# A change to a kernel

A Trainium2 kernel in raw Bass. Each change is traced through the code before it is run; then its result is given, and at the end why.

## The inputs

From the reference program:

~~~python
kernel_name = 'mk_metaformer_d2_conv_nhwc512_r4_d45907'
~~~

The reference program's inputs, by name, type and shape:

~~~text
x: float32 [8, 24, 24, 128]
L0_conv_wq_w: float32 [16, 128]
L0_conv_wq_b: float32 [16]
L0_conv_wk_w: float32 [16, 128]
L0_conv_wk_b: float32 [16]
L0_conv_wv_w: float32 [16, 128]
L0_conv_wv_b: float32 [16]
L0_conv_out_w: float32 [128, 16]
L0_conv_out_b: float32 [128]
L0_conv_w_bias_table: float32 [24, 24]
L0_ffn_router: float32 [128, 8]
L0_ffn_shared_gate: float32 [128, 64]
L0_ffn_shared_up: float32 [128, 64]
L0_ffn_shared_down: float32 [64, 128]
L0_ffn_W_gate: float32 [8, 128, 64]
L0_ffn_W_up: float32 [8, 128, 64]
L0_ffn_W_down: float32 [8, 64, 128]
L1_conv_Wq: float32 [128, 16]
L1_conv_Wk: float32 [128, 16]
L1_conv_Wv: float32 [128, 128]
L1_conv_gamma: float32 [1]
L1_ffn_switch_w: float32 [16, 128]
L1_ffn_switch_b: float32 [16]
L1_ffn_expert_w: float32 [16, 128, 128]
L1_ffn_expert_b: float32 [16, 128]
~~~

## The kernel

This version passes the check below. Parts that the changes do not touch are left out, as marked.

~~~python
from contextlib import ExitStack
import concourse.bass as bass
from concourse import mybir
F32 = mybir.dt.float32
F32R = mybir.dt.float32r
BF16 = mybir.dt.bfloat16
I32 = mybir.dt.int32
ALU = mybir.AluOpType
ACT = mybir.ActivationFunctionType
AX = mybir.AxisListType
B, S, C = 8, 24, 128
SS = S * S
# ... lines 13 to 46 left out
def metaformer_kernel(nc, A, out):
    ctx = ExitStack()
    with ctx:
# ... lines 50 to 322 left out
        after = N + 4 * NT * E2
# ... lines 324 to 644 left out
        with nc.Block() as block:
# ... lines 646 to 798 left out
            @block.vector
            def _(dve):
                d = Steps(dve, t_ok)
                def residual(i, p):
                    dve.wait_ge(zt[p], i + 1)
                    at = bass.ds(6 * i + 3 * p, 3)
                    nc.vector.tensor_tensor(R[:, at, :], R[:, at, :], bank[7][:, :CH].rearrange("p (t c) -> p t c", c=C),
                                            ALU.add).then_inc(R_ok, 1)
                def trip(i, first, then=None):
                    for u in range(UB):
                        q, n = use(i, u)
                        k = u % NB2
                        r = rows(k)
                        dve.wait_ge(s_ok[q], n + 1)
                        if k < NB2 - 1:
                            if k == 0:
                                dve.wait_ge(cb_in[u // NB2], 32 * (i + 1))
                            d.did(nc.vector.tensor_tensor(t4[q][:], cb[u // NB2][:, k, :], s4[q][:], ALU.mult))
                            d.wait()
                            dve.wait_ge(u_ps[q], UPS * i + sum(v % 2 == q and v % NB2 < NB2 - 1 for v in range(u + 1)))
                            dve.wait_ge(dn[q], n)
                            nc.vector.tensor_tensor(h4[q][:], bank[2 + q][:, :CH], t4[q][:],
                                                    ALU.mult).then_inc(h_ok[q], 1)
                        else:
                            dve.wait_ge(dn[q], n)
                            nc.vector.tensor_tensor(h4[q][:r], bank[q][r:2 * r, :CH], s4[q][:r],
                                                    ALU.mult).then_inc(h_ok[q], 1)
                        if u == 2 and not first:
                            residual(i - 1, 1)
                        if u == NB2 + 2:
                            residual(i, 0)
                        if then is not None:
                            then(u)
                def ahead(u):
                    if u < 6:
                        g = u // 3
                        for t in range(3 * (u % 3), 3 * (u % 3) + 3):
                            ins = nc.vector.bn_stats(st[g][:, t, :], R[:, GT * g + t, :])
                        if u % 3 == 2:
                            norm_moments(f, ins, GT, g, P, EPS_C, var5)
                    elif u < 9:
                        if u == 6:
                            dve.wait_ge(rs5, 1)
                        for t in range(3 * (u - 6), 3 * (u - 6) + 3):
                            ins = nc.vector.tensor_scalar(xn[0][:, t, :], R[:, t, :], sm[0][:, 4, t:t + 1],
                                                          rstd[0][:, t:t + 1], ALU.subtract, ALU.mult)
                        if u == 8:
                            ins.then_inc(xn5, 1)
                def first_image(u):
                    if u in (1, 3):
                        c = u // 2
                        dve.wait_ge(t_hi, c + 1)
                        at = slice(c * CH, (c + 1) * CH)
                        nc.vector.tensor_tensor(lT[:, at], bank[4][:, :CH], hT[:, at].bitcast(F32),
                                                ALU.subtract).then_inc(t_lo, 1)
                    elif u in (4, 5, 6):
                        if u == 4:
                            dve.wait_ge(rs5, 2)
                        for t in range(3 * (u - 4), 3 * (u - 4) + 3):
                            ins = nc.vector.tensor_scalar(xn[1][:, t, :], R[:, GT + t, :], sm[1][:, 4, t:t + 1],
                                                          rstd[1][:, t:t + 1], ALU.subtract, ALU.mult)
                        if u == 6:
                            ins.then_inc(xn5, 1)
                    elif u == NB2 + 2:
                        dve.wait_ge(sh_ok, 1)
                        nc.vector.scalar_tensor_tensor(
                            sQK[0][:].rearrange("r (h n) -> r h n", h=2), halves(psum[2]), konst[:, K_SGN + 1:K_SGN + 2],
                            sH[0][:].bitcast(F32).rearrange("r (h n) -> r h n", h=2),
                            ALU.mult, ALU.subtract).then_inc(st_ok, 1)
                f = Steps(dve, dve5)
                trip(0, True)
                with dve.Fori(1, TRIPS - 2) as i:
                    d.enter(i - 1, UPT)
                    trip(i, False)
                d.leave(TRIPS - 3)
                trip(TRIPS - 2, False, ahead)
                trip(TRIPS - 1, False, first_image)
                residual(TRIPS - 1, 1)
        local.close()
        GN = GT * P
# ... lines 879 to 885 stand in the diff
        local = ExitStack()
        ctx.callback(local.close)
        rs = [lsb(f"rs{p}", [P, NB_SS]) for p in range(2)]
        nmr = [lsb(f"nmr{p}", [P, GT]) for p in range(2)]
        tri = lsb("tri", [P, P], BF16)
        ones = lsb("ones", [P, P], BF16)
        oh = [lsb(f"oh{p}", [P, GT, E1], BF16) for p in range(2)]
        lg = [lsb(f"lg{p}", [P, GT, E1]) for p in range(2)]
        lx = [lsb(f"lx{p}", [P, GT, E1]) for p in range(2)]
        w1 = [lsb(f"w1_{p}", [P, GT, E1]) for p in range(2)]
        cm = [lsb(f"cm{p}", [P, 8, GT]) for p in range(2)]
        sidx = [lsb(f"sidx{p}", [P, GT], I32) for p in range(2)]
        var6, rs6, xn6 = (late_sem(n) for n in "var6 rs6 xn6".split())
        no_max = late_sem("no_max")
        v_ps, v_ok, e_ps, mx_ok, mT, mH, mL, et_ps, pt_ok, pv, o_ok, k6 = (
            late_sem(n) for n in "v_ps v_ok e_ps mx_ok mT mH mL et_ps pt_ok pv o_ok k6".split())
        l_tr, l_xt, l_ps, lg_ok, d6, ex6, oh6, cnt6, cr6, sx6, rr5, r6 = (
            late_sem(n) for n in "l_tr l_xt l_ps lg_ok d6 ex6 oh6 cnt6 cr6 sx6 rr5 r6".split())
        sc6 = late_sems("sc6")
        early.close()
        NBANK = 4
        BEHIND = 5
        DENSE_AT, WT_AT = ((1, 2, 3), (5, 6, 7)), (0, 4, 1)
        TR_AT, YE_AT = (0, 4, 1, 2), (3, 5, 6, 7)
        ROUTED = NG - 1
        DENSE = tuple(range(GT * ROUTED, NT))
        NXE, NYE = 9, 6
        xe = [lsb(f"xe{e}", [SR, 3, C]) for e in range(NXE)]
        fetched = [xn[0][:], xn[1][:], wide0[:, GT * C:2 * GT * C].rearrange("p (t c) -> p t c", c=C)]
        xeT = [wide0[:, 2 * GT * C + q * CH:2 * GT * C + (q + 1) * CH] for q in range(NBANK)]
        spare = wide0[:SR, 2 * GT * C + NBANK * CH:]
        ye = [spare[:, e * CH:(e + 1) * CH].rearrange("p (t c) -> p t c", c=C) for e in range(NYE)]
        dense_w = lsb("dense_w", [P, GT, E1])
        drop_w = lsb("drop_w", [P, GT])
        wT = lsb("wT", [E1, GT * P])
        xT3 = [xTf[0], xTf[1], lsb("xT3", [P, CH])]
        in7, st7 = late_sems("in7", E1), late_sems("st7", NYE)
        tr7, xt7, ym7, ye7 = (late_sem(n) for n in "tr7 xt7 ym7 ye7".split())
        dw9, wt9, wc9, q9, s9, b9 = (late_sem(n) for n in "dw9 wt9 wc9 q9 s9 b9".split())
        NPART = NT // 3
        ga8 = late_sems("ga8", ROUTED * 3)
        r8, d8o, o8 = late_sem("r8"), late_sem("d8o"), late_sem("o8")
        rows_in = slots[0:SLOTS, :].rearrange("(e p t) c -> e p t c", e=E1, t=3)
        rows_out = slots[SLOTS + N:, :].rearrange("(e p t) c -> e p t c", e=E1, t=3)
        out_t = out.rearrange("b h w c -> (b h w) c").rearrange("(t p) c -> p t c", p=P)
        def i_blocks(n):
            g, odd = n // 2, n % 2
            if not odd:
                return [(k * P, m, GT * g + k, 0) for k, (_, m) in enumerate(JB)]
            return [(0, P // 2, GT * g + NB_SS - 1, P // 2)] + [
                ((k + 1) * P, P, GT * g + NB_SS + k, 0) for k in range(NB_SS - 1)]
        def tiles(g):
            return slice(GT * g, GT * (g + 1))
        def ahead(n):
            g, chunks = ((n + 3) // 2, (0, 1)) if n % 2 else ((n + 2) // 2, (2,))
            return (g, chunks) if 0 <= g < NG else (None, ())
        def behind(n, lag):
            g = (n - lag) // 2
            return g if (n - lag) % 2 == 0 and 0 <= g < NG else None
        def xn_buffer(g):
            return xn[g % 2] if g < NG - 1 else wide0[:, :GT * C].rearrange("p (t c) -> p t c", c=C)
        def l_bank(g, c):
            return bank[0] if c == 2 and 2 * g + 5 > B else bank[4 + c % 2]
        def router_in(g, c):
            return xT3[c] if g == ROUTED else xTf[(3 * g + c) % 2]
        def e_pair(n, k):
            return 1 if n else 1 - k % 2
        def per_expert(c):
            return c.unsqueeze(2).to_broadcast([P, GT, E1])
        with nc.Block() as block:
            @block.gpsimd
            def _(pool):
                for g in range(BEFORE, NG):
                    p = g % 2
                    pool.wait_ge(var5, g + 1)
                    pool.wait_ge(xn5, g - 1)
                    norm_rstd(GT, p, P, rs5)
                    pool.wait_ge(rs5, g + 1)
                    pool.wait_ge(t_ps, 3 * (g - 1))
                    for t in range(GT):
# ... lines 966 to 987 left out
                scatter(1, range(0, SPLIT))
                rstd6(3)
                scatter(1, range(SPLIT, GT))
# ... lines 991 to 1035 left out
            def _(dve):
# ... lines 1037 to 1099 left out
                                                  ALU.mult))
                    r.wait()
                    r.did(nc.vector.tensor_reduce(c[:, 1], w1[p][:], AX.X, ALU.max))
                    r.wait()
                    nc.vector.tensor_tensor(oh[p][:], w1[p][:], per_expert(c[:, 1]), ALU.is_equal).then_inc(oh6, 1)
                def route_slot(g):
                    p = g % 2
                    c = cm[p]
                    dve.wait_ge(oh6, g + 1)
                    r.did(nc.vector.tensor_tensor(w1[p][:], oh[p][:],
                                                  konst[:, K_EB:K_EB + E1].unsqueeze(1).to_broadcast([P, GT, E1]),
                                                  ALU.mult))
                    r.wait()
                    r.did(nc.vector.tensor_reduce(c[:, 2], w1[p][:], AX.X, ALU.add))
                def place_counts(g):
                    p = g % 2
                    dve.wait_ge(cnt6, g + 1)
                    if g:
                        dve.wait_ge(cr6, g)
                    r.did(nc.vector.tensor_tensor(lg[p][:], bank[4][:, :GT * E1].rearrange("p (t e) -> p t e", e=E1),
                                                  carry[:, p].unsqueeze(1).to_broadcast([P, GT, E1]), ALU.add))
                    nc.vector.tensor_tensor(carry[:, 1 - p], bank[4][:, GT * E1:(GT + 1) * E1], carry[:, p],
                                            ALU.add).then_inc(cr6, 1)
                def place_sums(g):
                    p = g % 2
                    c = cm[p]
                    r.wait()
                    r.did(nc.vector.tensor_tensor(w1[p][:], lg[p][:], oh[p][:], ALU.mult))
                    dve.wait_ge(ex6, g + 1)
                    r.did(nc.vector.tensor_reduce(c[:, 3], lx[p][:], AX.X, ALU.add))
                    r.wait()
                    r.did(nc.vector.tensor_reduce(c[:, 4], w1[p][:], AX.X, ALU.add))
                    r.did(nc.vector.reciprocal(prob[:, tiles(g)], c[:, 3]))
                def place_index(g):
                    p = g % 2
                    c = cm[p]
                    r.wait()
                    r.did(nc.vector.tensor_scalar(c[:, 5], c[:, 4], float(CAP), None, ALU.is_le))
                    if g == ROUTED:
                        r.wait()
                        r.did(nc.vector.tensor_tensor(c[:, 6], c[:, 5], prob[:, tiles(g)], ALU.mult))
                        r.wait()
                        nc.vector.tensor_tensor(dense_w[:], oh[p][:], per_expert(c[:, 6]), ALU.mult).then_inc(dw9, 1)
                        nc.vector.tensor_tensor(drop_w[:], prob[:, tiles(g)], c[:, 6], ALU.subtract).then_inc(dw9, 1)
                        return
                    r.did(nc.vector.scalar_tensor_tensor(c[:, 6], c[:, 4], -1.0, c[:, 2], ALU.add, ALU.add))
                    r.wait()
                    trash = konst[:, K_N:K_N + NT][:, tiles(g)]
                    r.did(nc.vector.tensor_tensor(c[:, 6], c[:, 6], trash, ALU.subtract))
                    r.wait()
                    r.did(nc.vector.tensor_tensor(c[:, 6], c[:, 6], c[:, 5], ALU.mult))
                    r.wait()
                    r.did(nc.vector.tensor_tensor(c[:, 6], c[:, 6], trash, ALU.add))
                    r.wait()
                    if g >= 2:
                        dve.wait_ge(sc6[p], 16 * GT * (g // 2))
                    nc.vector.tensor_copy(sidx[p][:], c[:, 6]).then_inc(sx6, 1)
                    r.did(nc.vector.scalar_tensor_tensor(gidx[:, tiles(g)], c[:, 5], float(SLOTS + N), c[:, 6],
                                                         ALU.mult, ALU.add))
                d.base = BEFORE * NORM_STEPS
                nc.vector.tensor_copy(tri[:], konst[:, K_TRI:K_TRI + P]).then_inc(k6, 1)
                nc.vector.tensor_copy(ones[:], konst[:, K_ONE:K_ONE + P]).then_inc(k6, 1)
                for n in range(-2, LAST):
                    stats = n + 2 if n in (0, 1) else behind(n, 3)
                    for k in range(NB_SS):
                        if 0 <= n + 1 < B:
                            maximum(n + 1, k)
                        if k == 0 and 0 < n + 2 < B:
                            stack(n + 2)
                        if stats is not None and k < 3:
                            if k == 0 and n not in (0, 1):
                                dve.wait_ge(o_ok, NB_SS * 2 * (stats + 1))
                            if k == 0 and n in (0, 1):
                                dve.wait_ge(xn5, stats - 1)
                            elif k == 0 and stats >= 2:
                                dve.wait_ge(xn6, 3 * (stats - 1))
                            elif k == 0:
                                dve.wait_ge(xn5, stats + 3)
                            for t in range(3 * k, 3 * k + 3):
                                ins = nc.vector.bn_stats(st[stats % 2][:, t, :], R[:, GT * stats + t, :])
                        if k == 2 and behind(n, 5) is not None:
                            add_bias(behind(n, 5), 0)
                            add_bias(behind(n, 5), 1)
                        if k == 3 and 0 <= n - 1 < B:
# ... lines 1184 to 1190 stand in the diff
                                     var5 if n in (0, 1) else var6, mean=0.5 if n in (0, 1) else -0.5)
                    if n == -2:
# ... lines 1193 to 1199 stand in the diff
                        add_bias(behind(n, 5), 2)
                    if n > -2:
                        low_halves(n)
                    if 0 <= n - 1 < B:
                        attended(n - 1, (3, 4))
                def combine(part):
                    dve.wait_ge(ga8[part], 16 * 3)
                    for t in range(3 * part, 3 * part + 3):
                        ins = nc.vector.scalar_tensor_tensor(R[:, t, :], fetched[t // GT][:, t % GT, :], prob[:, t:t + 1],
                                                             R[:, t, :], ALU.mult, ALU.add)
                    ins.then_inc(r8, 1)
                count = 0
                def add_to(t, of, weight):
                    nonlocal count
                    if count >= 3:
                        dve.wait_ge(s9, count - 2)
                    at = R[:, GT * ROUTED + t, :]
                    nc.vector.scalar_tensor_tensor(at, of, weight, at, ALU.mult, ALU.add).then_inc(s9, 1)
                    count += 1
                def experts7():
                    for e in range(E1):
                        dve.wait_ge(ym7, e + 1)
                        if e >= NYE:
                            dve.wait_ge(st7[e % NYE], 16 * (e // NYE))
                        nc.vector.tensor_tensor(ye[e % NYE], bank[YE_AT[e % NBANK]][:SR, :CH].rearrange("p (t c) -> p t c", c=C),
                                                eb[:SR, e:e + 1, :].to_broadcast([SR, 3, C]), ALU.add).then_inc(ye7, 1)
                dve.wait_ge(dw9, 2)
                for step in range(12):
                    c, quad = divmod(step, 4)
                    if quad == 0:
                        for t in range(3 * c, 3 * c + 3):
                            add_to(t, xn_buffer(ROUTED)[:, t, :], drop_w[:, t:t + 1])
                    dve.wait_ge(q9, step + 1)
                    for e in range(4):
                        for t in range(3 * c, 3 * c + 3):
                            add_to(t, bank[DENSE_AT[step % 2][t % 3]][:, e * C:(e + 1) * C],
                                   dense_w[:, t, 4 * quad + e:4 * quad + e + 1])
                    if step == 3:
                        experts7()
                    if quad == 3:
                        dve.wait_ge(b9, c + 1)
                        dve.wait_ge(s9, count)
                        at = slice(GT * ROUTED + 3 * c, GT * ROUTED + 3 * c + 3)
                        nc.vector.tensor_tensor(R[:, at, :], R[:, at, :],
                                                bank[WT_AT[c % 2]][:, :CH].rearrange("p (t c) -> p t c", c=C),
                                                ALU.add).then_inc(d8o, 1)
                    if step >= BEHIND:
                        combine(step - BEHIND)
                for part in range(12 - BEHIND, ROUTED * 3):
                    combine(part)
            @block.scalar
            def _(act):
                def high_halves(n):
                    g, chunks = ahead(n)
                    for c in chunks:
                        act.wait_ge(t_ps, 3 * g + c + 1)
                        nc.scalar.activation(hT[:, g * GN + c * CH:g * GN + (c + 1) * CH], bank[4 + c % 2][:, :CH],
                                             ACT.Copy).then_inc(t_hi, 1)
                def router_copy(g, c):
                    act.wait_ge(l_tr, 3 * g + c + 1)
                    if 3 * g + c >= 2:
                        act.wait_ge(l_ps, 3 * g if g == ROUTED else 3 * g + c - 1)
                    nc.scalar.activation(router_in(g, c)[:], l_bank(g, c)[:, :CH], ACT.Copy).then_inc(l_xt, 1)
                for n in range(-3, LAST):
                    g = behind(n, 4)
                    for k in range(NB_SS):
                        if 0 <= n < B:
                            m = JB[k][1]
                            act.wait_ge(et_ps, NB_SS * n + k + 1)
                            if k == 0 and n >= 2:
                                act.wait_ge(pv, NB_SS * (n - 1))
                            at = slice(PT_AT[n % 2], PT_AT[n % 2] + SS)
                            nc.scalar.activation(PT[n % 2][:m, k, at].rearrange("j (h n) -> j h n", h=2),
                                                 halves(psum[0], m), ACT.Exp).then_inc(pt_ok, 1)
                        if k == 0 and 0 < n + 2 < B:
                            act.wait_ge(qk_ps, n + 3)
                            if n >= 0:
                                act.wait_ge(st_ok, n + 1)
                            nc.scalar.activation(sH[n % 2][:].rearrange("r (h n) -> r h n", h=2), halves(psum[2]),
                                                 ACT.Copy, scale=konst[:, K_SGN:K_SGN + 1]).then_inc(sh_ok, 1)
                        if k == 1 and behind(n, 5) is not None:
                            router_copy(behind(n, 5), 0)
                            router_copy(behind(n, 5), 1)
                        if k == 1 and behind(n, 6) is not None:
                            p = behind(n, 6) % 2
                            act.wait_ge(d6, behind(n, 6) + 1)
                            nc.scalar.activation(lx[p][:], lx[p][:], ACT.Exp).then_inc(ex6, 1)
                        if g is not None and k < 3:
# ... lines 1288 to 1311 left out
                    if behind(n, 5) is not None:
                        router_copy(behind(n, 5), 2)
# ... lines 1314 to 1334 left out
            def _(pe):
# ... lines 1336 to 1396 left out
                        last = nc.tensor.matmul(psum[0][:, h * 512:h * 512 + HALF], Q[n % 3][:, j0:j0 + P],
                                                K[n % 3][:, h * HALF:(h + 1) * HALF], start=True, stop=True)
                    last.then_inc(et_ps, 1)
                def maxima_row(n):
                    pe.wait_ge(mx_ok, NB_SS * (n + 1))
                    for k, (i0, _) in enumerate(JB):
                        last = nc.tensor.transpose(psum[1][:, i0:i0 + P], mx[n % 2][:, k:k + P], ident)
                    last.then_inc(mT, 1)
                def attend(n, k):
                    i0 = i_blocks(n)[k][0]
                    if k == 0:
                        pe.wait_ge(pt_ok, NB_SS * (n + 1))
                        pe.wait_ge(v_ok, n + 1)
                    if k in (0, 3) and n:
                        pe.wait_ge(o_ok, NB_SS * (n - 1) + (3 if k == 0 else NB_SS))
                    for jk in range(NB_SS):
                        last = nc.tensor.matmul(bank[6 + k // 3][:, k % 3 * (C + 1):(k % 3 + 1) * (C + 1)],
                                                PT[n % 2][:, jk, i0:i0 + P], V[n % 2][:, jk, :],
                                                start=jk == 0, stop=jk == NB_SS - 1)
                    last.then_inc(pv, 1)
                def router_transposes(g, c):
                    pe.wait_ge(xn6, 3 * g + c + 1)
                    if c == 0:
                        banks_empty()
                    elif c == 2 and l_bank(g, c) is not bank[0]:
                        banks_empty()
                    elif c == 2 and 2 * g + 5 > B + 2:
                        pe.wait_ge(lg_ok, 3 * g)
                    for t in range(3):
                        last = nc.tensor.transpose(l_bank(g, c)[:, t * P:(t + 1) * P],
                                                   xn_buffer(g)[:, 3 * c + t, :], ident)
                    last.then_inc(l_tr, 1)
                    issued["L"] += 1
                def logits(g, c):
                    pe.wait_ge(l_xt, 3 * g + c + 1)
                    for t in range(3):
                        last = nc.tensor.matmul(l_bank(g, c)[:, CH + t * E1:CH + (t + 1) * E1],
                                                router_in(g, c)[:, t * P:(t + 1) * P], rt1[:], start=True, stop=True)
                    last.then_inc(l_ps, 1)
                def counts(g):
                    banks_empty()
                    pe.wait_ge(k6, 2)
                    pe.wait_ge(oh6, g + 1)
                    o = bank[4]
                    nc.tensor.matmul(o[:, :GT * E1], tri[:], oh[g % 2][:].rearrange("p t e -> p (t e)"),
                                     start=True, stop=False, skip_group_check=True)
                    for t in range(GT):
                        later = GT - t
                        last = nc.tensor.matmul(
                            o[:, (t + 1) * E1:(GT + 1) * E1].rearrange("p (k e) -> p k e", e=E1), ones[:],
                            oh[g % 2][:, t:t + 1, :].to_broadcast([P, later, E1]),
                            start=False, stop=t == GT - 1, skip_group_check=True)
                    last.then_inc(cnt6, 1)
                    issued["C"] += 1
                def dense(step, tiles3):
                    c, quad = divmod(step, 4)
                    for t in tiles3:
                        last = nc.tensor.matmul(bank[DENSE_AT[step % 2][t]], xT3[c][:, t * P:(t + 1) * P],
                                                ew[:, 4 * quad:4 * quad + 4, :].rearrange("c e f -> c (e f)"),
                                                start=True, stop=True)
                    if tiles3[-1] == 2:
                        last.then_inc(q9, 1)
                for n in range(-2, LAST):
                    g = behind(n, 5)
                    for k in range(NB_SS):
                        if 0 <= n - 1 < B and k < NB_SS - 1:
                            attend(n - 1, k)
                        if 0 <= n + 1 < B:
                            energies(n + 1, k)
                        if 0 <= n < B:
                            energies_T(n, k)
                        if k == 0 and 0 < n + 2 < B:
                            project_qk(n + 2)
                        if k == 1 and g is not None:
                            router_transposes(g, 0)
                            router_transposes(g, 1)
                        if k == 2 and g is not None:
                            logits(g, 0)
                            logits(g, 1)
                        if k == 3 and 0 <= n < B:
# ... lines 1477 to 1483 stand in the diff
                            counts(behind(n, 6))
                        if 0 <= n - 1 < B and k == NB_SS - 1:
                            attend(n - 1, k)
                    if 0 <= n + 1 < B:
                        maxima_row(n + 1)
                    if g is not None:
                        logits(g, 2)
                    transposes(n)
                def product(e):
                    q = e % NBANK
                    if e == 1:
                        pe.wait_ge(s9, 51)
                    pe.wait_ge(xt7, e + 1)
                    if e >= NBANK:
                        pe.wait_ge(ye7, e - NBANK + 1)
                    for t in range(3):
                        last = nc.tensor.matmul(bank[YE_AT[q]][:SR, t * C:(t + 1) * C],
                                                xeT[q][:, t * SR:(t + 1) * SR], ew[:, e, :], start=True, stop=True)
                    last.then_inc(ym7, 1)
                pe.wait_ge(mL, B)
                dense(0, (1, 2))
                banks_empty()
                pe.wait_ge(o_ok, NB_SS * B)
                dense(1, (0, 1, 2))
                pe.wait_ge(s9, 15)
                dense(2, (0, 1, 2))
                pe.wait_ge(s9, 27)
                dense(3, (0, 1, 2))
                for e in range(E1):
                    q = e % NBANK
                    if e == 2:
                        pe.wait_ge(s9, 39)
                    pe.wait_ge(in7[e], 16)
                    if e >= NBANK:
                        pe.wait_ge(xt7, e - NBANK + 1)
                    for t in range(3):
                        last = nc.tensor.transpose(bank[TR_AT[q]][:, t * SR:(t + 1) * SR], xe[e % NXE][:, t, :], ident[:SR, :SR])
                    last.then_inc(tr7, 1)
                    if e >= 2:
                        product(e - 2)
                for e in range(E1 - 2, E1):
                    product(e)
                pe.wait_ge(ye7, E1)
                for t in range(GT):
                    last = nc.tensor.transpose(bank[WT_AT[t // 4]][:E1, t % 4 * P:(t % 4 + 1) * P], dense_w[:, t, :], ident)
                last.then_inc(wt9, 1)
                for step in range(3, 12):
                    c, quad = divmod(step, 4)
                    if step == 4:
                        pe.wait_ge(wc9, 1)
                    if step > 3:
                        pe.wait_ge(s9, 51 * ((step - 2) // 4) + 3 + 12 * ((step - 2) % 4 + 1))
                        dense(step, (0, 1, 2))
                    if quad == 3:
                        pe.wait_ge(wc9, 1)
                        if c >= 2:
                            pe.wait_ge(d8o, c - 1)
                        for t in range(3):
                            last = nc.tensor.matmul(bank[WT_AT[c % 2]][:, t * P:(t + 1) * P],
                                                    wT[:, (3 * c + t) * P:(3 * c + t + 1) * P], ebr[:],
                                                    start=True, stop=True)
                        last.then_inc(b9, 1)
        local.close()
def constants():
    import numpy as np
    k = np.zeros((P, K_COLS), np.float32)
    row = np.arange(P)
    k[:, K_ID:K_ID + P] = np.eye(P)
    k[:, K_TRI:K_TRI + P] = row[:, None] <= row[None, :]
    k[:, K_ONE:K_ONE + P] = 1
    k[:G96, K_DIAG:K_DIAG + G96] = row[:G96, None] // S == row[None, :G96] // S
    for e in range(E2):
        k[e, K_SEL + e * H2:K_SEL + (e + 1) * H2] = 1
        k[32 + e, K_SEL + e * H2:K_SEL + (e + 1) * H2] = 1
    high = np.where(row < 64, row < 32, row % 32 < 16)
    k[:, K_SGN] = np.where(high, -1, 1)
    k[:, K_SGN + 1] = np.where(high, 0, 1)
    k[:, K_PRI:K_PRI + E2] = E2 - np.arange(E2)
    k[:, K_PRI + 16:K_PRI + 32] = E1 - np.arange(E1)
    k[:, K_EB:K_EB + E1] = np.arange(E1) * 3 * SR
# ... lines 1564 to 1601 left out
~~~

## The check

Each version is built for the chip and then run in the instruction-level simulator with its race detector on. The run must end, and the outputs must be finite and agree with the reference within bounds. A version can fail by a data race, a semaphore race, a deadlock, NaN or inf, wrong values, a read of memory that it has not written, or a refusal by the build. The simulator fills memory that was never written with NaN and refuses most reads of bytes that still belong to an earlier tile. The race detector takes semaphore waits and drains, with what follows from them, as order. Queue order serves between TensorE's matmuls and transposes, except in the row-tile case below; on another engine it does not order a compute instruction's write after an earlier compute instruction's read, whatever the distance. It also counts as data races, when nothing orders them, two engines on one PSUM bank and 32-partition quadrant, reads included; two matmuls from different row tiles of one tiling mode into one bank and quadrant; and two Pool instructions in which different Q7 cores both read or both write the same 16 partitions, the cores being counted from each operand's start partition. A wait on an engine's compute instruction covers its earlier compute instructions. Most reads of SBUF or PSUM bytes last written under another tensor's name are refused, padding included.

## Change 1, to the kernel above

~~~diff
--- before.py
+++ after.py
@@ -879,7 +879,7 @@
         JB = [(k * P, min(P, SS - k * P)) for k in range(NB_SS)]
         PT = pt_tiles
         PT_AT = [0, P - SS % P]
-        SPLIT = 3
+        SPLIT = 4
         LAST = B + 5
         gidx = sb("gidx", [P, NT], I32)
         prob = sb("prob", [P, NT])
@@ -1184,7 +1184,11 @@
                             attended(n - 1, (0, 1, 2))
                         if k < 3 and behind(n, 6) is not None:
                             (route_max, route_first, route_slot)[k](behind(n, 6))
-                        if k == 4 and behind(n, 6) is not None:
+                        if k == 2 and n == B:
+                            place_counts(behind(n, 6))
+                            place_sums(behind(n, 6))
+                            place_index(behind(n, 6))
+                        if k == 4 and n != B and behind(n, 6) is not None:
                             place_counts(behind(n, 6))
                     if stats is not None:
                         norm_moments(d, ins, GT, stats % 2, P, EPS_C if n in (0, 1) else EPS_T,
@@ -1193,7 +1197,7 @@
                         low_halves(n)
                     if 0 <= n + 1 < B:
                         low_row(n + 1)
-                    if behind(n, 6) is not None:
+                    if n != B and behind(n, 6) is not None:
                         place_sums(behind(n, 6))
                         place_index(behind(n, 6))
                     if behind(n, 5) is not None:
@@ -1477,7 +1481,7 @@
                             project_v(n)
                         if k == (4 if n < B else 1) and g is not None:
                             router_transposes(g, 2)
-                        if k == 4 and behind(n, 6) is not None:
+                        if k == (2 if n == B else 4) and behind(n, 6) is not None:
                             if behind(n, 6) == ROUTED:
                                 pe.wait_ge(pt_ok, NB_SS * B)
                                 dense(0, (0,))
~~~

### Trace

1. Hunks in order.
   - `SPLIT` 3→4: Pool issues tiles 0..3 of `scatter(1, …)` before `rstd6(3)` and tiles 4..8 after it. This touches `sidx[1]`, `sc6[1]` and `rs6`.
   - DVE gains, at `k == 2 and n == B`, `place_counts`, `place_sums` and `place_index`. The `k == 4` form is excluded at n = B. These touch bank 4, `lg`, `carry`, `w1`, `cm`, `prob`, `sidx`, `gidx`, `cnt6`, `cr6`, `ex6` and `sx6`.
   - The end-of-trip `place_sums` and `place_index` are excluded at n = B.
   - PE: `counts` moves from k = 4 to k = 2 at n = B. It writes bank 4 and increments `cnt6`.

2. Numbers. SS = 576 gives NB_SS = 5. N = 4608 gives NT = 36, GT = 9, NG = 4, ROUTED = 3, LAST = 13. `behind(n, 6)` is 0, 1, 2, 3 at n = 6, 8, 10, 12. At n = 8 it is g = 1, p = 1, `behind(8, 5)` is None and `behind(8, 3)` is None. Each group still runs once, on both engines: n = 6, 10, 12 by the old path and n = 8 by the new one. First trip (n = -2) and last trip (n = 12) are unchanged.

3. Does DVE reach `place_counts(1)` with its inputs on the way? DVE at n = 8: k = 0 `route_max`, k = 1 `route_first` (`oh6` becomes 2), k = 2 `route_slot`, then `wait_ge(cnt6, 2)`. PE at n = 8: attend(7, 0), attend(7, 1), attend(7, 2), then `counts(1)` with `k6 >= 2` and `oh6 >= 2`. Both are satisfied by work that stands before DVE's wait.

4. Can PE stick before `counts(1)`? attend(7, 0) needs `pt_ok >= 40`, from ACT's five exponentials of n = 7; `v_ok >= 8`; and `o_ok >= 5*6 + 3 = 33`, from `attended(6, (0, 1, 2))` at DVE n = 7, k = 3. The producer of `v_ok` is left out. DVE's printed work at n = 8, k < 3 is only routing, and the old `attended(7, (0, 1, 2))` at k = 3 already needed attend(7, 0..2), so a DVE producer would have to precede it. No new edge forms here.

5. `banks_empty()` is left out. Which uses of banks 4 and 5 precede it? The last `transposes` are at n = 4, since `ahead(5)` gives group 4, outside NG. `project_v(7)` is at n = 7. Router group 1 ends with `logits(1, 2)` at the close of n = 7, and `add_bias(1, 2)` stands in DVE's n = 7, before n = 8. PE issues nothing on those banks between k = 2 and the old k = 4, only attend(7, 3), which uses bank 7. The set to be drained is therefore the same at both places.

6. Bank 4 afterwards: `router_transposes(2, 0)` at n = 9 calls `banks_empty()` after `issued["C"] += 1`, exactly as before. ACT's copies of group 2 wait for `l_tr`, behind that. attend(7, 3) and attend(7, 4) write bank 7 while DVE reads bank 4, so different banks are in use.

7. `wait_ge(ex6, 2)` now stands before `attended(7, (0, 1, 2))`. ACT's exponential is at n = 8, k = 1, waiting for `d6 >= 2`; by its position that comes from `route_max`. Ahead of it on ACT is the left-out k = 0 work of group 2. That group is images 4 and 5, whose statistics DVE made at n = 7; image 7's residual lies in group 3. No printed line ties it to DVE after k = 2.

8. Same-engine hazards now that `attended` no longer separates the calls. DVE queue order alone does not make a read-after-write safe in the Trainium skill's Vector engine page, so waits are needed.
   - `lg[1]` is overwritten after its routing readers; `route_slot`'s `wait_ge(oh6, 2)` covers those.
   - `w1[1]` is read by `route_slot`'s last reduction. `place_sums` opens with `r.wait()` after the `lg` step, which covers that reduction and the new `lg`.
   - `c[:, 2]` is read in `place_index`, after two more `r.wait()` calls.
   - `carry[:, 1]` was written by group 0, covered by `wait_ge(cr6, 1)`. `carry[:, 0]` was read by group 0's first add, ahead of that same increment.

9. Is anything interleaved damaged? `attended(7, …)` now follows `place_index(1)`. It works for `o_ok`, with PE's attend(7, 3) waiting on `o_ok >= 35`, image 6 complete at n = 7. attend(7, 3) and attend(7, 4) do not wait for `attended(7, …)`, so the delay closes no circle.

10. `sidx[1]` at g = 1 is its first writing, so skipping the `sc6` wait for g < 2 is right. At g = 3 the function returns before `sidx`. `sx6` still rises in the order 0, 1, 2. Earlier scatters read `xn[1]`, which ACT filled at n = 6. Group 3 uses `wide0`, so `xn[1]` is not rewritten in this loop.

11. `SPLIT = 4`: `range(0, 4)` plus `range(4, 9)` is still nine scatters, so `sc6[1]` totals 144. Does `rstd6(3)` behind one more scatter deadlock? Scatter 1 needs `place_index(1)` at DVE n = 8; `rstd6(3)` needs `var6` from n = 9. Both precede consumers at n = 10. The body of `scatter` is left out, but the arguments shown partition the tiles.

12. Weighing: the riskiest new access is PE's earlier write to bank 4, followed by DVE's read. `oh6`, `banks_empty()` and `wait_ge(cnt6, g + 1)` close it. The riskiest wait is `ex6` at k = 2, fed by ACT k = 1. No printed line fails; the forecast is that the version passes, with residual doubt in the left-out lines.

Verdict before the run: it passes the check (chance of passing: 86 in 100).

### Result

The version passed the check.

## Why change 1 passed

A near version read memory that it had not written, or went out of bounds:

~~~text
RuntimeError: Attempt to read data for sbuf tensor cm1 (id: 98) accessed memory that's potentially conflicting with
  - cb0 (line 131, 
~~~

From that version to this one:

~~~diff
--- before.py
+++ after.py
@@ -880,5 +880,5 @@
         PT = pt_tiles
         PT_AT = [0, P - SS % P]
-        SPLIT = 6
+        SPLIT = 4
         LAST = B + 5
         gidx = sb("gidx", [P, NT], I32)
@@ -1181,12 +1181,12 @@
                             add_bias(behind(n, 5), 0)
                             add_bias(behind(n, 5), 1)
+                        if k == 3 and 0 <= n - 1 < B:
+                            attended(n - 1, (0, 1, 2))
+                        if k < 3 and behind(n, 6) is not None:
+                            (route_max, route_first, route_slot)[k](behind(n, 6))
                         if k == 2 and n == B:
                             place_counts(behind(n, 6))
                             place_sums(behind(n, 6))
                             place_index(behind(n, 6))
-                        if k == 3 and 0 <= n - 1 < B:
-                            attended(n - 1, (0, 1, 2))
-                        if k < 3 and behind(n, 6) is not None:
-                            (route_max, route_first, route_slot)[k](behind(n, 6))
                         if k == 4 and n != B and behind(n, 6) is not None:
                             place_counts(behind(n, 6))
~~~

The easiest place to break is DVE at n = 8, k = 2, where the moved `place_counts`, `place_sums` and `place_index` share the k = 2 step with `route_slot(1)`. In this version `(route_max, route_first, route_slot)[k](behind(n, 6))` stands above `if k == 2 and n == B:`. Thus `r.did(nc.vector.tensor_reduce(c[:, 2], w1[p][:], AX.X, ALU.add))` writes `cm1` before `place_index` reads `c[:, 2]` in `scalar_tensor_tensor(c[:, 6], c[:, 4], -1.0, c[:, 2], ALU.add, ALU.add)`. The `r.wait()` that opens `place_sums` covers that write.

The near version had the two blocks the other way round. Group 1 is the first to use `cm[1]`, so `c[:, 2]` had no write under that name. The message reports a read of `cm1` conflicting with `cb0`, whose bytes lie there. It names no column; `c[:, 2]` is the likely one, being the only column whose first writer moved behind its reader.

The deciding rule comes from the stated check and the message: most reads of bytes last written under another tensor's name are refused, and this VectorE read is one of them. The near version also had `SPLIT = 6`, which does not touch this order.

On PE, `oh6 >= 2` and DVE's `cnt6 >= 2` order the earlier `counts(1)`. `banks_empty()` is left out.

The trace in hindsight. The forecast was right. Step 3 sets out the deciding order, `route_slot` at k = 2 and then the `cnt6` wait, and step 8 closes the read of `c[:, 2]` with the waits after its write. Step 12 ranked the bank 4 write and the `ex6` wait higher than this read, which is the one the near version broke.



Steps 4, 5, 7 and 11 leaned on left-out lines: the producer of `v_ok`, `banks_empty()`, ACT's group 2 work and the body of `scatter`. The pass settles those doubts for the checker, and settles nothing about the chip.

To carry over. When a later stage is pulled into the same loop step as the stage that feeds it, check which block stands first in the code, and look at the first use of each double buffer, where no earlier group's values hide a read before the write.
